# A change to a kernel

A Trainium2 kernel in raw Bass. Each change is traced through the code before it is run; then its result is given, and at the end why.

## The inputs

The reference program's inputs, by name, type and shape:

~~~text
x: float32 [8, 64, 256, 4]
x_txt: int32 [8, 77]
L0_tok_Wq_w: float32 [64, 64]
L0_tok_Wq_b: float32 [64]
L0_tok_Wk_w: float32 [64, 64]
L0_tok_Wk_b: float32 [64]
L0_tok_Wv_w: float32 [64, 64]
L0_tok_Wv_b: float32 [64]
L0_tok_w_bias: float32 [256, 256]
L0_tok_out_w: float32 [256, 256]
L0_tok_out_b: float32 [256]
L0_tok_ln_g: float32 [256]
L0_tok_ln_b: float32 [256]
L0_tok_local_mask: bool [256, 256]
L0_txt_emb_table: float32 [50257, 64]
L0_txt_conv_w: float32 [3, 64, 64]
L0_txt_conv_b: float32 [64]
L0_txt_spos0: float32 [64, 64]
L0_txt_spos1: float32 [64, 64]
L0_attn_q_proj_weight: float32 [256, 256]
L0_attn_k_proj_weight: float32 [256, 256]
L0_attn_v_proj_weight: float32 [256, 256]
L0_attn_o_proj_weight: float32 [256, 256]
L0_ffn_w_gate: int32 [768, 256]
L0_ffn_w_up: int32 [768, 256]
L0_ffn_w_down: int32 [256, 768]
~~~

## The kernel

This version passes the check below. Parts that the changes do not touch are left out, as marked.

~~~python
from contextlib import ExitStack
import numpy as np
import concourse.bass as bass
from concourse import mybir
B, F, L, H4, D = 8, 64, 256, 4, 64
MODEL = H4 * F
T = 77
S = L + T
HEADS, HD = 16, 16
HIDDEN = 768
P = 128
TILES = [(0, P), (P, P), (2 * P, T)]
KEND = [P, 2 * P, S]
QW = [S, S - P, T]
QOFF = [0, S, 2 * S - P]
PW = sum(QW)
CH = MODEL // P
HC = HIDDEN // P
SB = -(-S // 32)
EPS = 1e-5
STK_PARTS = 6
RUNS_Q = [(0, 3), (0, 2), (0, 1)]
RUNS_K = [(0, 3), (1, 2), (2, 1)]
STK = HD * STK_PARTS
MASKED = -1e30
LAST = B - 1
PAIRS = B // 2 - 1
PE_MAX_ORDER = ("r2 x0 r3 q0 o0 o1 r4 o2 r5 q1 r6 q2 r7 r8 q3 m0 d0 r9 d1 r10 d2 r11 v0 r12 v1 r13 v2 m1 f0").split()
ACT_MAX_ORDER = "x0 q0 q1 m0 q2 w0 q3 v0 v1 v2 m1 f0".split()
DVE_MAX_ORDER = "r2 r3 r4 o0 o1 r5 q0 o2 w0 r6 m0 q1 r7 r8 q2 r9 q3 r10 r11 d0 d1 r12 d2 r13 m1 f0".split()
POOL_MAX_ORDER = "w0 q0 q1 q2 q3".split()
PE_ORDER = "s0 s1 g0 u0 s2 w0 g1 u1 s3 g2 s4 u2 w1 g3 s5 u3 s6 g4 w2 u4 s7 g5 u5 r0 r1 w3".split()
ACT_ORDER = "s0 s1 t0 s2 h0 t1 s3 h1 t2 a0 s4 h2 t3 s5 a1 h3 s6 t4 a2 h4 s7 t5 h5".split()
DVE_ORDER = "a0 h0 n0 h1 h2 n1 h3 h4 n2 h5 r0 r1 n3".split()
POOL_ORDER = "s0 s1 a0 s2 h0 s3 h1 s4 h2 s5 h3 s6 p0 h4 s7 h5 p1".split()
HSCALE = 2.0 ** -4
ARENA = 13706
MIX_AVG, MIX_NORM = 5, 7
LN_STEPS = 8
HH = HEADS // 2
SM = [unit for h in (0, HH)
      for unit in [(0, h, HH, 4), (1, h, 4, 2), (1, h + 4, 4, 2)] + [(2, h + 2 * i, 2, 1) for i in range(4)]]
SMH = len(SM) // 2
def build(nc, x_mix, x_flat, tokens, pos, wkv, wq, bq, bk, bv, wbt, maskt, outw, rows3,
          emb, convw, spos, wqkv_t, wo_t, rmask, wgu, wd, out):
    f32, bf16, f16 = mybir.dt.float32, mybir.dt.bfloat16, mybir.dt.float16
    i32, u8 = mybir.dt.int32, mybir.dt.uint8
    ALU, ACT, AX = mybir.AluOpType, mybir.ActivationFunctionType, mybir.AxisListType
    ctx = ExitStack()
    with ctx:
        def sb(name, shape, dt=f32):
            return ctx.enter_context(nc.sbuf_tensor(name, shape, dt))
        def sem(name):
            return ctx.enter_context(nc.semaphore(name))
# ... lines 55 to 62 left out
        def carver():
            at = [0]
            def take(*dims, dt=f32, rows=P):
                words = int(np.prod(dims)) // (1 if dt == f32 else 2)
                part = arena[0:rows, at[0]:at[0] + words]
                at[0] += words
                assert at[0] <= ARENA
                part = part if dt == f32 else part.bitcast(dt)
                names = "abcd"[:len(dims)]
                return part.rearrange(f"p ({' '.join(names)}) -> p {' '.join(names)}", **dict(zip(names, dims)))
            return take
        early, late = carver(), carver()
# ... lines 75 to 83 left out
        selT = early(2, B // 2, T)
        wkv_sb = early(4 * F)
        wq_sb = early(P)
        bq_sb, bqh, bk_sb, ebk, ebk2, bv_sb, bvh = (early(1) for _ in range(7))
        wb_sb = early(2, L)
        wbm = early(2, L)
        ew = early(2, L)
        outw_sb = early(CH, MODEL)
        rows_sb = early(3, MODEL)
        xs = early(2, L)
        xf = early(2, MODEL)
        xfb = early(2, MODEL)
        ekv = early(2, 2, MODEL)
        tq = early(CH, L)
        sg = early(CH, L)
        rden = early(CH, L)
        yr = early(CH, L)
        yT = early(CH, L)
        hpre = early(2, MODEL)
# ... lines 103 to 125 left out
        QS, KS = ([x[:, :].rearrange("p (h t) -> p h t", h=HEADS) for x in xs2] for xs2 in (qstack, kstack))
        V = [sb(f"V{p}", [P, 3, HEADS, 32])[:, :, :, :] for p in range(2)]
# ... lines 128 to 135 left out
        OT = sb("OT", [P, 2, S])
# ... lines 137 to 157 left out
            .rearrange("p (c n) -> p c n", c=HC)
        bank = [ctx.enter_context(nc.psum_tensor(f"bank{i}", [P, 1024], f32)) for i in range(4)]
        half = [bank[0], bank[1]]
        PB = [bank[2][:, 0:512], bank[2][:, 512:1024]]
        TAIL = [(PB[0], PB[1]), (bank[0][:, 0:512], bank[0][:, 512:1024])]
        OB, MB = bank[3][:, 0:512], bank[3][:, 512:1024]
        TAIL_DOWN = [x[:, 0:MODEL] for x in (MB, OB, bank[1])]
        qk_dram = [nc.dram_tensor(f"qk_parts{p}", [2, CH, 3, P, S], bf16).ap() for p in range(2)]
        m_dram = [nc.dram_tensor(f"max_rows{p}", [2 * HH, S], bf16).ap() for p in range(2)]
        names = """loaded_tok loaded_text loaded_mixw loaded_outw loaded_wb loaded_rows loaded_attw loaded_ffw consts_ready gathered
        text_dve text_tr text_act text_mm ffw_cast mix_consts ew_ready
        x_loaded xf_loaded xfb_ready den_ready hn_ready kv_mm q_mm ek_ready tq_ready ekv_ready sg_ready nd_mm
        mixout_mm mix_avg mix_norm mix_rstd att_rstd ffn_rstd hg_ready resid_ready packed
        att_ln xt_tr xt_copied qk_mm part1 rest_ready part2 part3 v_mm v_copied stack_ones
        parts_stored stacked0 stacked1 row_max_mm row_max maxima_ready mt_tr mt_copied m_stored m_loaded0 m_loaded1
        st_mm exp_done selected pv_mm norm_steps normed oproj_mm attn_added
        ffn_ln att_applied ffn_applied fxt_tr fx_hi fx_lo gate_mm up_mm tanh_done a_ready h_ready h_hi h_lo down_mm final_ready
        out_stored held_pool held_dve held_sync held_act""".split()
        s = {n: sem(n) for n in names}
        block = ctx.enter_context(nc.Block())
        def since(n, k):
            return not isinstance(n, int) or n >= k
        def before(n, k):
            return not isinstance(n, int) or n < k
        def prep_banks(n):
            return PB if since(n, 1) else [PB[1], MB]
        @block.sync
        def _(sp):
            def load(dst, src, name):
                sp.dma_start(dst, src).then_inc(s[name], 16)
            def load_x(n):
                load(xs[:, :, :], x_mix[bass.ds(n, 1)].rearrange("a p h l -> (a p) h l"), "x_loaded")
            load_x(0)
            load(wkv_sb[:, :], wkv, "loaded_mixw")
            for dst, src in ((bk_sb, bk), (bq_sb, bq), (bv_sb, bv)):
                load(dst[:, :], src, "loaded_mixw")
            load(outw_sb[:, :, :], outw, "loaded_outw")
            load(rows_sb[:, :, :], rows3, "loaded_rows")
            weights = [[(wqkv_sb[:, :, :, :], wqkv_t, "loaded_attw"), (wo_sb[:, :, :], wo_t, "loaded_attw"),
                        (row_mask[:, :], rmask, "loaded_attw")],
                       [(stage_gu[:, 0], wgu[:, 0], "loaded_ffw")], [(stage_gu[:, 1], wgu[:, 1], "loaded_ffw")],
                       [(stage_d, wd, "loaded_ffw")]]
            def next_batch(n):
                sp.wait_ge(s["q_mm"], n)
                load_x(n)
            for n in range(1, 5):
                next_batch(n)
                for dst, src, name in weights[n - 1]:
                    load(dst, src, name)
            next_batch(5)
            next_batch(6)
            def store_parts(n, par):
                for part in range(3):
                    sp.wait_ge(s[f"part{part + 1}"], 4 * n + 4)
                    for qk, slot in enumerate((part, 2 - part)):
                        sp.dma_start(qk_dram[par][qk, :, slot].rearrange("c p t -> p c t"),
                                     parts[:, part, 2 * qk:2 * qk + 2, :]).then_inc(s["parts_stored"], 16)
            def load_stacks(n, par, reused=True):
                sp.wait_ge(s["parts_stored"], 96 * (n + 1))
                sp.sem_inc(s["held_sync"], 1)
                if reused:
                    sp.wait_ge(s["st_mm"], 16 * (n - 1))
                for qk, (dst, runs) in enumerate([(qstack[par], RUNS_Q), (kstack[par], RUNS_K)]):
                    rows = qk_dram[par][qk].rearrange("c r (i h) t -> (r i) c (h t)", i=HD)
                    r = 0
                    for first, count in runs:
                        sp.dma_start(dst[HD * r:HD * (r + count), :].rearrange("p (c w) -> p c w", c=CH),
                                     rows[HD * first:HD * (first + count)]).then_inc(s[f"stacked{par}"], 16)
                        r += count
            def max_rows(n, par, hf):
                sp.wait_ge(s["mt_copied"], 2 * n + hf + 1)
                sp.dma_start(m_dram[hf], mT[hf][:, :]).then_inc(s["m_stored"], 16)
                sp.wait_ge(s["m_stored"], 16 * (2 * n + hf + 1))
                sp.dma_start(QS[par][STK:STK + 2, HH * hf:HH * hf + HH, :],
                             m_dram[hf].rearrange("(r h) t -> r h t", r=2)).then_inc(s[f"m_loaded{hf}"], 16)
            def store_out(n):
                sp.wait_ge(s["final_ready"], 3 * n + 3)
                sp.sem_inc(s["held_sync"], 1)
                for dst, src in ((out[bass.ds(n, 1), 0:L, :].rearrange("a (t p) m -> p (a t) m", p=P),
                                  ost[:, 0:2, :]),
                                 (out[bass.ds(n, 1), L:S, :].rearrange("a p m -> (a p) m"), ost[0:T, 2, :])):
                    sp.dma_start(dst, src).then_inc(s["out_stored"], 16)
            def step(n, par):
                max_rows(n, par, 0)
                if before(n, LAST):
                    store_parts(n + 1, 1 - par)
                if since(n, 2):
                    store_out(n - 2)
                max_rows(n, par, 1)
                if before(n, LAST):
                    load_stacks(n + 1, 1 - par, since(n, 1))
            store_parts(0, 0)
            next_batch(LAST)
            load_stacks(0, 0, False)
            step(0, 0)
            step(1, 1)
            with sp.Fori(1, PAIRS) as i:
                step(2 * i, 0)
                step(2 * i + 1, 1)
            step(B - 2, 0)
            step(LAST, 1)
            store_out(B - 2)
            store_out(B - 1)
            sp.wait_ge(s["out_stored"], 32 * B)
            for hf in range(2):
                sp.wait_ge(s[f"m_loaded{hf}"], 16 * B)
        @block.gpsimd
        def _(pool):
            g = nc.gpsimd
            pool.dma_start(tok_sb[:, :], tokens).then_inc(s["loaded_tok"], 16)
            def load_xf(n):
                pool.dma_start(xf[:, :, :], x_flat[bass.ds(n, 1)].rearrange("a p t m -> (a p) t m")) \
                    .then_inc(s["xf_loaded"], 16)
            g.memset(ident[:, :], 0.0).then_inc(s["consts_ready"], 1)
            g.memset(identb[:, :], 0.0).then_inc(s["consts_ready"], 1)
            g.memset(causal[:, :], 0.0).then_inc(s["consts_ready"], 1)
            g.memset(nhalf[:, :], -0.5).then_inc(s["consts_ready"], 1)
            g.memset(one[:, :], 1.0).then_inc(s["consts_ready"], 1)
            pool.wait_ge(s["consts_ready"], 5)
            for m in (ident, identb):
                g.affine_select(out=m[:, :], in_=m[:, :], compare_op=ALU.not_equal, fill=1.0, base=0,
                                pattern=[[-1, P]], channel_multiplier=1).then_inc(s["consts_ready"], 1)
            g.affine_select(out=causal[:, :], in_=causal[:, :], compare_op=ALU.is_ge, fill=MASKED, base=0,
                            pattern=[[-1, P]], channel_multiplier=1).then_inc(s["consts_ready"], 1)
            pool.wait_ge(s["loaded_tok"], 16)
            for n in range(B):
                g.indirect_dma_start(emb_sb[:, n, :], None, emb,
                                     bass.IndirectOffsetOnAxis(tok_sb[:, n:n + 1], 0)) \
                    .then_inc(s["gathered"], 16)
            load_xf(0)
            for p in range(2):
# ... lines 289 to 293 left out
            for p in range(2):
                for b in range(2):
                    g.memset(V[p].rearrange("p t (c b j) w -> p t c b j w", b=2, j=4)[:, :, :, b, :, HD * (1 - b)],
                             1.0).then_inc(s["stack_ones"], 1)
            pool.wait_ge(s["loaded_rows"], 16)
            bias_row, gain_row, shift_row = (rows_sb[:, r:r + 1, :].to_broadcast([P, 2, MODEL]) for r in range(3))
            def residual_in(n):
                pool.wait_ge(s["xf_loaded"], 16 * (n + 1))
                if since(n, 1):
                    pool.wait_ge(s["mix_norm"], MIX_NORM * (n - 1) + 1)
                g.tensor_tensor(xfb[:, :, :], xf[:, :, :], bias_row, ALU.add).then_inc(s["xfb_ready"], 1)
                if before(n, LAST):
                    pool.wait_ge(s["xfb_ready"], n + 1)
                    pool.sem_inc(s["held_pool"], 1)
                    load_xf(n + 1)
            def inverse_root(n, counted, count, dst, src, done):
                pool.wait_ge(s[counted], count)
                g.tensor_tensor(dst[:, :], src[:, :], nhalf[:, 0:src.shape[1]], ALU.pow).then_inc(s[done], 1)
            def norm_scales(n, ln, nm, ve, rs, nb, rstd, steps=LN_STEPS):
                inverse_root(n, ln, steps * (n + 1), rs, ve, rstd)
                pool.wait_ge(s[rstd], 2 * n + 1)
                g.tensor_tensor(nb[:, :], nm[:, :], rs[:, :], ALU.mult).then_inc(s[rstd], 1)
            def mix_scales(n):
                norm_scales(n, "mix_norm", nm_m, ve_m, rs_m, nb_m, "mix_rstd", MIX_NORM)
            def gain(n):
                pool.wait_ge(s["hn_ready"], 2 * (n + 1))
                g.tensor_tensor(hg[:, :, :], hn[:, :, :], gain_row, ALU.mult).then_inc(s["hg_ready"], 1)
                pool.wait_ge(s["hg_ready"], n + 1)
                g.tensor_tensor(resid[:, bass.ds(n, 1), 0:2, :].rearrange("p a t m -> p (a t) m"), hg[:, :, :],
                                shift_row, ALU.add).then_inc(s["resid_ready"], 1)
            def att_inverse_root(n):
                norm_scales(n, "att_ln", nm_a, ve_a, rs_a, nb_a, "att_rstd")
            def third_part(n, c):
                pool.wait_ge(s["part2"], 4 * n + c + 1)
                g.tensor_tensor(parts[:, 2, c, :], rest[:, c, :], parts[:, 1, c, :], ALU.subtract) \
                    .then_inc(s["part3"], 1)
# ... lines 330 to 337 left out
            def pack(n, c):
                pool.wait_ge(s["normed"], 4 * n + 2 * c + 2)
                if since(n, 1) and c == 0:
                    pool.wait_ge(s["oproj_mm"], 3 * n)
                g.tensor_tensor(OT[:, c, :], oh[:, 2 * c, :], oh[:, 2 * c + 1, :], ALU.add) \
                    .then_inc(s["packed"], 1)
            def low_half(n, c):
                pool.wait_ge(s["h_hi"], HC * n + c + 1)
                g.tensor_tensor(hTl[:, c, :], hh[:, c % 2, :], hTh[:, c, :], ALU.subtract) \
                    .then_inc(s["h_lo"], 1)
            def ffn_inverse_root(n):
                norm_scales(n, "ffn_ln", nm_f, ve_f, rs_f, nb_f, "ffn_rstd")
            residual_in(0)
            residual_in(1)
            mix_scales(0)
            def mix_step(n):
                gain(n - 2)
                residual_in(n)
                mix_scales(n - 1)
            mix_step(2)
            att_inverse_root(0)
            mix_step(3)
            mix_step(4)
            for c in range(4):
                third_part(0, c)
            for n in range(5, B):
                mix_step(n)
            gain(LAST - 1)
            att_inverse_root(1)
            mix_scales(LAST)
            gain(LAST)
            def step(n):
                for item in POOL_MAX_ORDER:
                    kind, k = item[0], int(item[1])
                    if kind == "w" and since(n, 1):
                        ffn_inverse_root(n - 1)
                    elif kind == "q" and before(n, LAST):
                        if k == 0:
                            pool.wait_ge(s["parts_stored"], 96 * (n + 1))
                        third_part(n + 1, k)
                for item in POOL_ORDER:
                    kind, k = item[0], int(item[1])
                    if kind == "s":
                        keep_past(n, k)
                    elif kind == "p":
                        pack(n, k)
                    elif kind == "a" and before(n, LAST - 1):
                        att_inverse_root(n + 2)
                    elif kind == "h" and since(n, 1):
                        low_half(n - 1, k)
# ... lines 388 to 397 left out
        def _(act):
            a = nc.scalar
            act.dma_start(wq_sb[:, :], wq).then_inc(s["loaded_mixw"], 16)
            act.dma_start(wb_sb[:, :, :], wbt).then_inc(s["loaded_wb"], 16)
            act.dma_start(mask_sb[:, :, :], maskt).then_inc(s["loaded_wb"], 16)
            act.dma_start(pos_sb[:, :], pos).then_inc(s["loaded_text"], 16)
            act.dma_start(conv_sb[:, :, :], convw).then_inc(s["loaded_text"], 16)
            for b in range(2):
                act.dma_start(spos_sb[F * b:F * b + F, :, :], spos).then_inc(s["loaded_text"], 16)
            act.wait_ge(s["loaded_mixw"], 80)
            a.activation(ebk[:, :], bk_sb[:, :], ACT.Exp).then_inc(s["ew_ready"], 1)
            a.mul(bqh[:, :], bq_sb[:, :], 0.5).then_inc(s["ew_ready"], 1)
            act.wait_ge(s["mix_consts"], 1)
            a.activation(ew[:, :, :], wbm[:, :, :], ACT.Exp).then_inc(s["ew_ready"], 1)
            act.wait_ge(s["ew_ready"], 3)
            a.mul(ebk2[:, :], ebk[:, :], 2.0).then_inc(s["ew_ready"], 1)
            def key_exps(n):
                for t in range(2):
                    act.wait_ge(s["kv_mm"], 2 * n + t + 1)
                    if since(n, 1) and t == 0:
                        act.wait_ge(s["nd_mm"], 2 * n)
                    kv = half[0][:, 512 * t:512 * t + 512].rearrange("p (h w) -> p h w", h=2)
                    a.activation(ekv[:, t, 1, :].rearrange("p (h w) -> p h w", h=2), kv[:, :, 0:P], ACT.Exp) \
                        .then_inc(s["ek_ready"], 1)
            def query_gate(n):
                act.wait_ge(s["q_mm"], n + 1)
                if since(n, 1):
                    act.wait_ge(s["sg_ready"], n)
                a.activation(tq[:, :, :], PB[0].rearrange("p (c l) -> p c l", c=CH), ACT.Tanh, scale=0.5,
                             bias=bqh[:, 0:1]).then_inc(s["tq_ready"], 1)
                act.wait_ge(s["tq_ready"], n + 1)
                if since(n, 1):
                    act.wait_ge(s["mix_avg"], MIX_AVG * n)
                a.activation(sg[:, :, :], tq[:, :, :], ACT.Identity, bias=one[:, 0:1]).then_inc(s["sg_ready"], 1)
            def denominators(n):
                for c in range(CH):
                    act.wait_ge(s["nd_mm"], 2 * n + c + 1)
                    if since(n, 1) and c == 0:
                        act.wait_ge(s["mix_avg"], MIX_AVG * n)
                    a.activation(rden[:, c, :], half[1][:, 512 * c + L:512 * c + 2 * L], ACT.Copy,
                                 scale=ebk2[:, 0:1]).then_inc(s["den_ready"], 1)
            def mix_apply(n):
                act.wait_ge(s["mix_rstd"], 2 * (n + 1))
                if since(n, 1):
                    act.wait_ge(s["hg_ready"], n)
                for t in range(2):
                    a.activation(hn[:, t, :], hpre[:, t, :], ACT.Identity, bias=nb_m[:, t:t + 1],
                                 scale=rs_m[:, t:t + 1]).then_inc(s["hn_ready"], 1)
            def mix_step(n):
                denominators(n)
                key_exps(n + 1)
                if since(n, 2):
                    mix_apply(n - 2)
                query_gate(n + 1)
            act.wait_ge(s["consts_ready"], 8)
            def cast_ffn_weights(k):
                act.wait_ge(s["loaded_ffw"], 48)
                dst, src = ((wgu_sb[:, 0], stage_gu[:, 0]), (wgu_sb[:, 1], stage_gu[:, 1]), (wd_sb[:, :, :], stage_d))[k]
                a.copy(dst, src).then_inc(s["ffw_cast"], 1)
# ... lines 457 to 463 left out
            def xt_copy(n):
                act.wait_ge(s["xt_tr"], n + 1)
                if since(n, 1):
                    act.wait_ge(s["v_mm"], 3 * n)
                for c in range(CH):
                    a.copy(xlnT[:, c, :], prep_banks(n)[c][:, 0:S]).then_inc(s["xt_copied"], 1)
            def first_parts(n, c):
                act.wait_ge(s["qk_mm"], 4 * n + c + 1)
                if since(n, 1) and c == 0:
                    act.wait_ge(s["parts_stored"], 96 * n)
                a.copy(parts[:, 0, c, :], prep_banks(n)[c % 2][:, 0:S]).then_inc(s["part1"], 1)
            def second_parts(n, c):
                act.wait_ge(s["rest_ready"], 4 * n + c + 1)
                a.copy(parts[:, 1, c, :], rest[:, c, :]).then_inc(s["part2"], 1)
            def v_copy(n, par, t):
                r = TILES[t][1]
                act.wait_ge(s["v_mm"], 3 * n + t + 1)
                if since(n, 2) and t == 0:
                    act.wait_ge(s["pv_mm"], 4 * (n - 1))
                for b in range(2):
                    a.copy(V[par].rearrange("p t (c b j) w -> p t c b j w", b=2, j=4)
                           [0:r, t, :, b, :, HD * b:HD * b + HD],
                           prep_banks(n)[t % 2][0:r, 0:MODEL].rearrange("p (c b j w) -> p c b j w", c=2, b=2, j=4)[:, :, b]) \
                        .then_inc(s["v_copied"], 1)
            def chunk(n, c):
                first_parts(n, c)
                second_parts(n, c)
            def mt_copy(n, hf):
                act.wait_ge(s["mt_tr"], 2 * n + hf + 1)
                if since(n, 1):
                    act.wait_ge(s["m_stored"], 16 * (2 * n + hf - 1))
                a.copy(mT[hf][:, :], OB[0:2 * HH, :].bitcast(bf16)[:, 0:S]).then_inc(s["mt_copied"], 1)
            def norm_apply(n, tiles, rs, nb, rstd, applied, dst):
                act.wait_ge(s[rstd], 2 * n + 2)
                act.sem_inc(s["held_act"], 1)
                for t in tiles:
                    a.activation(dst[:, t, :], resid[:, bass.ds(n, 1), t, :].rearrange("p a m -> p (a m)"),
                                 ACT.Identity, bias=nb[:, t:t + 1], scale=rs[:, t:t + 1]).then_inc(s[applied], 1)
            def att_apply(n, tiles=range(3)):
                if since(n, 1):
                    act.wait_ge(s["xt_tr"], n)
                norm_apply(n, tiles, rs_a, nb_a, "att_rstd", "att_applied", xln)
            def ffn_apply(n):
                if since(n, 1):
                    act.wait_ge(s["fxt_tr"], n)
                norm_apply(n, range(3), rs_f, nb_f, "ffn_rstd", "ffn_applied", xlnf)
# ... lines 510 to 518 left out
            def fx_high(n):
                act.wait_ge(s["fxt_tr"], n + 1)
                if since(n, 1):
                    act.wait_ge(s["up_mm"], HC * n)
                a.copy(xfh[:, :, :], bank[2][:, :].rearrange("p (c w) -> p c w", c=2)[:, :, 0:S]) \
                    .then_inc(s["fx_hi"], 1)
            def gate_tanh(n, c, src=PB[0]):
                act.wait_ge(s["gate_mm"], HC * n + c + 1)
                if since(n, 1) or c >= 2:
                    act.wait_ge(s["a_ready"], HC * n + c - 1)
                a.activation(tg[:, c % 2, :], src[:, 0:S], ACT.Tanh, scale=0.5 / 127.0).then_inc(s["tanh_done"], 1)
            def h_high(n, c):
                act.wait_ge(s["h_ready"], HC * n + c + 1)
                if since(n, 1) and c == 0:
                    act.wait_ge(s["down_mm"], 3 * n)
                a.copy(hTh[:, c, :], hh[:, c % 2, :]).then_inc(s["h_hi"], 1)
            def step(n, par):
                for item in ACT_MAX_ORDER:
                    kind, k = item[0], int(item[1])
                    if kind == "m":
                        mt_copy(n, k)
                    elif kind in "xqv" and before(n, LAST):
                        if kind == "x":
                            xt_copy(n + 1)
                        elif kind == "q":
                            chunk(n + 1, k)
                        else:
                            v_copy(n + 1, 1 - par, k)
                    elif kind in "wf" and since(n, 1):
                        (ffn_apply if kind == "w" else fx_high)(n - 1)
                for item in ACT_ORDER:
                    kind, k = item[0], int(item[1])
                    if kind == "s":
                        exps(n, k)
                    elif kind == "a" and before(n, LAST - 1):
                        att_apply(n + 2, (k,))
                    elif kind in "th" and since(n, 1):
                        (gate_tanh if kind == "t" else h_high)(n - 1, k)
# ... lines 557 to 571 left out
            act.wait_ge(s["stack_ones"], 8)
            denominators(6)
            v_copy(0, 0, 0)
            key_exps(7)
            v_copy(0, 0, 1)
            mix_apply(4)
            v_copy(0, 0, 2)
            query_gate(7)
            cast_ffn_weights(0)
            denominators(7)
            mix_apply(5)
            cast_ffn_weights(1)
            cast_ffn_weights(2)
            mix_apply(6)
            att_apply(1)
            mix_apply(7)
            act.wait_ge(s["ffw_cast"], 3)
            step(0, 0)
            step(1, 1)
            with act.Fori(1, PAIRS) as i:
                step(2 * i, 0)
                step(2 * i + 1, 1)
            step(B - 2, 0)
            step(LAST, 1)
# ... lines 596 to 603 left out
        def _(dve):
# ... lines 605 to 607 left out
            v.memset(xcT[F:F + 1, :, :], 1.0).then_inc(s["text_dve"], 1)
            dve.wait_ge(s["loaded_wb"], 32)
            v.tensor_tensor(wbm[:, :, :], wb_sb[:, :, :], mask_sb[:, :, :], ALU.mult).then_inc(s["mix_consts"], 1)
            xe = resid[0:T, :, 2, 0:F]
            x1 = resid[0:T, :, 2, 2 * F:3 * F]
            def text_embed():
                dve.wait_ge(s["loaded_text"], 64)
                dve.wait_ge(s["gathered"], 16 * B)
                dve.wait_ge(s["text_dve"], 3)
                v.scalar_tensor_tensor(out=xe, in0=emb_sb[:, :, :], scalar=float(F) ** 0.5,
                                       in1=pos_sb[:, :].unsqueeze(1).to_broadcast([T, B, F]),
                                       op0=ALU.mult, op1=ALU.add).then_inc(s["text_dve"], 1)
            def text_columns():
                dve.wait_ge(s["text_tr"], 1)
                for k, b in enumerate((PB[1], MB)):
                    v.tensor_copy(xcT[0:F, 4 * k:4 * k + 4, 2:T + 2],
                                  b[0:F, 0:4 * T].rearrange("p (b t) -> p b t", b=4)) \
                        .then_inc(s["text_dve"], 1)
            def text_softmax_in():
                dve.wait_ge(s["text_mm"], 1)
                v.tensor_copy(x1, PB[1][0:T, :].rearrange("p (n f) -> p n f", n=B)).then_inc(s["text_dve"], 1)
                dve.wait_ge(s["text_dve"], 7)
                v.tensor_reduce(smx[:, 0, :], xe, axis=AX.X, op=ALU.max).then_inc(s["text_dve"], 1)
# ... lines 631 to 645 left out
            def text_selectors():
                for k, b in enumerate((PB[1], MB)):
                    dve.wait_ge(s["text_tr"], 2 + k)
                    v.tensor_copy(selT[:, k, :, :], b[:, 0:4 * T].rearrange("p (b t) -> p b t", b=4)) \
                        .then_inc(s["text_dve"], 1)
            def text_positions():
                for odd, bank_ in enumerate((PB[1], MB)):
                    dve.wait_ge(s["text_mm"], 2 + odd)
                    v.tensor_copy(resid[0:T, :, 2, :].rearrange("p (m o) (k w f) -> p o k m w f", o=2, k=2, w=2)
                                  [:, odd, :, :, 1, :],
                                  bank_[0:T, :].rearrange("p (k m f) -> p k m f", k=2, m=B // 2)) \
                        .then_inc(s["text_dve"], 1)
            def mix_kv(n, t):
                dve.wait_ge(s["ek_ready"], 2 * n + t + 1)
                kv = half[0][:, 512 * t:512 * t + 512].rearrange("p (h w) -> p h w", h=2)
                v.tensor_tensor(ekv[:, t, 0, :].rearrange("p (h w) -> p h w", h=2),
                                ekv[:, t, 1, :].rearrange("p (h w) -> p h w", h=2), kv[:, :, P:2 * P],
                                ALU.mult).then_inc(s["ekv_ready"], 1)
            def mix_divide(n, c):
                dve.wait_ge(s["den_ready"], 2 * n + c + 1)
                v.reciprocal(rden[:, c, :], rden[:, c, :]).then_inc(s["mix_avg"], 1)
            def mix_average(n, c):
                dve.wait_ge(s["mix_avg"], MIX_AVG * n + 2 * c + 1)
                v.scalar_tensor_tensor(out=yr[:, c, :], in0=rden[:, c, :], scalar=ebk[:, 0:1],
                                       in1=half[1][:, 512 * c:512 * c + L],
                                       op0=ALU.mult, op1=ALU.mult).then_inc(s["mix_avg"], 1)
            def mix_gate(n):
                dve.wait_ge(s["mix_avg"], MIX_AVG * n + 4)
                dve.wait_ge(s["sg_ready"], n + 1)
                if since(n, 1):
                    dve.wait_ge(s["mixout_mm"], n)
                v.scalar_tensor_tensor(out=yT[:, :, :], in0=yr[:, :, :], scalar=bvh[:, 0:1], in1=sg[:, :, :],
                                       op0=ALU.add, op1=ALU.mult).then_inc(s["mix_avg"], 1)
            def mix_norm(n):
                dve.wait_ge(s["mixout_mm"], n + 1)
                dve.wait_ge(s["xfb_ready"], n + 1)
                if since(n, 1):
                    dve.wait_ge(s["hn_ready"], 2 * n)
                v.tensor_tensor(hpre[:, :, :], OB.rearrange("p (t m) -> p t m", t=2), xfb[:, :, :], ALU.add) \
                    .then_inc(s["mix_norm"], 1)
                dve.wait_ge(s["mix_norm"], MIX_NORM * n + 1)
                for t in range(2):
                    v.bn_stats(st_m[:, t, :], hpre[:, t, :]).then_inc(s["mix_norm"], 1)
                dve.wait_ge(s["mix_norm"], MIX_NORM * n + 3)
                dve.sem_inc(s["held_dve"], 1)
                for t in range(2):
                    v.bn_aggr(mv_m[:, t, :], st_m[:, t, :]).then_inc(s["mix_norm"], 1)
                dve.wait_ge(s["mix_norm"], MIX_NORM * n + 5)
                v.tensor_scalar(nm_m[:, :], mv_m[:, :, 0], -1.0, None, ALU.mult).then_inc(s["mix_norm"], 1)
                v.tensor_scalar(ve_m[:, :], mv_m[:, :, 1], EPS, None, ALU.add).then_inc(s["mix_norm"], 1)
            dve.wait_ge(s["loaded_mixw"], 80)
            v.tensor_scalar(bvh[:, :], bv_sb[:, :], 0.5, None, ALU.mult).then_inc(s["mix_consts"], 1)
            v.memset(mx[:, :, :], 0.0).then_inc(s["mix_consts"], 1)
            v.memset(MB[:, S:32 * SB], 1.0).then_inc(s["mix_consts"], 1)
            dve.wait_ge(s["mix_consts"], 4)
            dve.wait_ge(s["ew_ready"], 4)
            def mix_step(n, text_first=None, text_last=None):
                for c in range(CH):
                    mix_divide(n, c)
                    if before(n, LAST):
                        mix_kv(n + 1, c)
                    mix_average(n, c)
                mix_gate(n)
                if text_first:
                    text_first()
                if since(n, 1):
                    mix_norm(n - 1)
                if text_last:
                    text_last()
# ... lines 715 to 721 left out
            def norm_stats(n, name, stats, mv, nm, ve):
# ... lines 723 to 732 left out
                v.tensor_scalar(ve[:, :], mv[:, :, 1], EPS, None, ALU.add).then_inc(s[name], 1)
            def att_stats(n):
                dve.wait_ge(s["resid_ready"], n + 1)
                dve.sem_inc(s["held_dve"], 1)
                if since(n, 1):
                    dve.wait_ge(s["att_applied"], 3 * n)
                dve.sem_inc(s["held_dve"], 1)
                norm_stats(n, "att_ln", st_a, mv_a, nm_a, ve_a)
            def take_rest(n, c):
                dve.wait_ge(s["part1"], 4 * n + c + 1)
                if since(n, 1):
                    dve.wait_ge(s["part3"], 4 * n + c - 3)
                v.tensor_tensor(rest[:, c, :], prep_banks(n)[c % 2][:, 0:S], parts[:, 0, c, :], ALU.subtract) \
                    .then_inc(s["rest_ready"], 1)
            def row_max(n, u):
                t, h0, nh, per = SM[u]
                rows = TILES[t][1]
                dve.wait_ge(s["row_max_mm"], len(SM) * n + u + 1)
                src = half[u % 2][0:rows, :].rearrange("p (h w) -> p h w", h=nh)[:, :, 0:KEND[t]]
                v.tensor_reduce(mx[0:rows, t, h0:h0 + nh], src, axis=AX.X, op=ALU.max).then_inc(s["row_max"], 1)
# ... lines 753 to 761 left out
            def add_attention(n, t):
                rows = TILES[t][1]
                dve.wait_ge(s["oproj_mm"], 3 * n + (2 if t < 2 else 3))
                src = (MB[:, 0:MODEL], MB[:, MODEL:2 * MODEL], OB[:, 0:MODEL])[t]
                r = resid[0:rows, bass.ds(n, 1), t, :].rearrange("p a m -> p (a m)")
                v.tensor_tensor(r, r, src[0:rows, :], ALU.add).then_inc(s["attn_added"], 1)
# ... lines 768 to 782 left out
            def ffn_stats(n):
                dve.wait_ge(s["attn_added"], 3 * n + 3)
                dve.sem_inc(s["held_dve"], 1)
                if since(n, 1):
                    dve.wait_ge(s["ffn_applied"], 3 * n)
                dve.sem_inc(s["held_dve"], 1)
                norm_stats(n, "ffn_ln", st_f, mv_f, nm_f, ve_f)
            def fx_low(n):
                dve.wait_ge(s["fx_hi"], n + 1)
                if since(n, 1):
                    dve.wait_ge(s["up_mm"], HC * n)
                v.tensor_tensor(xfl[:, :, :], bank[2][:, :].rearrange("p (c w) -> p c w", c=2)[:, :, 0:S],
                                xfh[:, :, :], ALU.subtract).then_inc(s["fx_lo"], 1)
# ... lines 796 to 814 left out
            def step(n):
                for item in DVE_MAX_ORDER:
                    kind, k = item[0], int(item[1:])
                    if kind == "r":
                        row_max(n, k)
                    elif kind == "m":
                        split_max(n, k)
                    elif kind == "q" and before(n, LAST):
                        take_rest(n + 1, k)
                    elif kind == "o" and since(n, 1):
                        add_attention(n - 1, k)
                    elif kind == "w" and since(n, 1):
                        ffn_stats(n - 1)
                    elif kind == "f" and since(n, 1):
                        fx_low(n - 1)
                    elif kind == "d" and since(n, 2):
                        finish(n - 2, k)
                for item in DVE_ORDER:
                    kind, k = item[0], int(item[1])
                    if kind == "n":
                        normalise(n, k)
                    elif kind == "r" and before(n, LAST):
                        row_max(n + 1, k)
                    elif kind == "a" and before(n, LAST - 1):
                        att_stats(n + 2)
                    elif kind == "h" and since(n, 1):
                        hidden(n - 1, k)
            def text_out():
                text_positions()
                dve.wait_ge(s["text_dve"], 18)
                att_stats(0)
            mix_step(3, None, text_out)
            def rests(c0):
                take_rest(0, c0)
                take_rest(0, c0 + 1)
            mix_step(4, lambda: rests(0))
            mix_step(5, lambda: rests(2))
            mix_step(6)
            mix_step(LAST)
            row_max(0, 0)
            row_max(0, 1)
            att_stats(1)
            mix_norm(LAST)
            dve.wait_ge(s["loaded_attw"], 48)
            step(0)
            step(1)
            with dve.Fori(2, B - 2) as n:
                step(n)
            step(B - 2)
            step(LAST)
            for t in range(3):
# ... lines 866 to 875 left out
        def _(pe):
            mm, tr = nc.tensor.matmul, nc.tensor.transpose
            def text_transpose():
                pe.wait_ge(s["consts_ready"], 8)
                pe.wait_ge(s["text_dve"], 4)
                for n in range(B):
                    last = tr((PB[1], MB)[n // 4][0:F, T * (n % 4):T * (n % 4) + T], resid[0:T, n, 2, 0:F], ident[0:T, 0:T])
                last.then_inc(s["text_tr"], 1)
            def text_convolve():
                pe.wait_ge(s["loaded_text"], 64)
                pe.wait_ge(s["text_dve"], 6)
                for n in range(B):
                    for tap in range(3):
                        last = mm(PB[1][0:T, n * F:(n + 1) * F], xcT[:, n, tap:tap + T], conv_sb[:, tap, :],
                                  start=(tap == 0), stop=(tap == 2))
                last.then_inc(s["text_mm"], 1)
            def text_transpose_selectors():
                pe.wait_ge(s["text_dve"], 14)
                for k, b in enumerate((PB[1], MB)):
                    for m in range(B // 2):
                        last = tr(b[:, T * m:T * m + T], selx[:, k, 2 * m:2 * m + 2, :].rearrange("p n f -> p (n f)"),
                                  ident[0:T, 0:T])
                    last.then_inc(s["text_tr"], 1)
            def text_soft_positions():
                pe.wait_ge(s["text_dve"], 16)
                for odd, bank_ in enumerate((PB[1], MB)):
                    r0 = F * odd
                    for k in range(2):
                        for m in range(B // 2):
                            o = F * (B // 2 * k + m)
                            last = mm(bank_[0:T, o:o + F], selT[r0:r0 + F, k, m, :], spos_sb[r0:r0 + F, k, :],
                                      start=True, stop=True)
                    last.then_inc(s["text_mm"], 1)
            def key_value(n):
                pe.wait_ge(s["x_loaded"], 16 * (n + 1))
                for t in range(2):
                    if since(n, 1):
                        pe.wait_ge(s["ekv_ready"], 2 * n)
                    for h in range(2):
                        last = mm(half[0][:, 512 * t + 256 * h:512 * t + 256 * h + 256],
                                  xs[:, h, P * t:P * t + P], wkv_sb[:, :], start=True, stop=True)
                    last.then_inc(s["kv_mm"], 1)
            def queries(n):
                if since(n, 1):
                    pe.wait_ge(s["tq_ready"], n)
                for h in range(2):
                    last = mm(PB[0][:, L * h:L * h + L], wq_sb[:, :], xs[:, h, :], start=True, stop=True)
                last.then_inc(s["q_mm"], 1)
            def averages(n):
                pe.wait_ge(s["ekv_ready"], 2 * n + 2)
                for c in range(CH):
                    if since(n, 1):
                        pe.wait_ge(s["mix_avg"], MIX_AVG * (n - 1) + 2 * c + 2)
                    for nd in range(2):
                        for t in range(2):
                            last = mm(half[1][:, 512 * c + L * nd:512 * c + L * nd + L],
                                      ekv[:, t, nd, P * c:P * c + P], ew[:, t, :], start=(t == 0), stop=(t == 1))
                    last.then_inc(s["nd_mm"], 1)
            def mix_project(n):
                pe.wait_ge(s["mix_avg"], MIX_AVG * (n + 1))
                if since(n, 1):
                    pe.wait_ge(s["mix_norm"], MIX_NORM * (n - 1) + 1)
                for t in range(2):
                    for c in range(CH):
                        last = mm(OB[:, MODEL * t:MODEL * t + MODEL], yT[:, c, P * t:P * t + P], outw_sb[:, c, :],
                                  start=(c == 0), stop=(c == CH - 1))
                last.then_inc(s["mixout_mm"], 1)
            def mix_step(n):
                averages(n)
                key_value(n + 1)
                if since(n, 1):
                    mix_project(n - 1)
                queries(n + 1)
            pe.wait_ge(s["loaded_mixw"], 80)
            key_value(0)
            queries(0)
            pe.wait_ge(s["ew_ready"], 4)
            mix_step(0)
            pe.wait_ge(s["loaded_outw"], 16)
            text_transpose()
            mix_step(1)
            text_convolve()
            mix_step(2)
            text_transpose_selectors()
            def transpose_tokens(src, name, banks=PB):
                for t, (t0, rows) in enumerate(TILES):
                    for c in range(CH):
                        last = tr(banks[c][:, t0:t0 + rows], src[0:rows, t, P * c:P * c + P], ident[0:rows, 0:rows])
                last.then_inc(s[name], 1)
            def att_transpose(n):
# ... lines 966 to 970 left out
                if not since(n, 2):
                    pe.wait_ge(s["text_dve"], 18)
                    pe.wait_ge(s["tq_ready"], B if n == 1 else 1)
                transpose_tokens(xln, "xt_tr", prep_banks(n))
            def query_key(n, c):
# ... lines 976 to 1057 left out
            def ffn_transpose(n):
                pe.wait_ge(s["ffn_applied"], 3 * (n + 1))
                if not before(n, LAST):
                    pe.wait_ge(s["h_ready"], HC * n)
                else:
                    pe.wait_ge(s["v_copied"], 6 * B if isinstance(n, int) and n == B - 2 else 6 * (n + 3))
                transpose_tokens(xlnf, "fxt_tr")
            def ffn_product(n, c, gu, dst):
                for kc in range(CH):
                    for x in (xfh, xfl):
                        last = mm(dst[:, 0:S], wgu_sb[:, gu, kc, P * c:P * c + P], x[:, kc, :],
                                  start=(kc == 0 and x is xfh), stop=(kc == CH - 1 and x is xfl))
                last.then_inc(s[("gate_mm", "up_mm")[gu]], 1)
            def gate(n, c):
                if c == 0:
                    pe.wait_ge(s["fx_lo"], n + 1)
                else:
                    pe.wait_ge(s["a_ready"], HC * n + c)
                ffn_product(n, c, 0, PB[0])
            def up(n, c):
                if c:
                    pe.wait_ge(s["h_ready"], HC * n + c)
                ffn_product(n, c, 1, PB[1])
            def down_products(dst, t, c):
                t0, rows = TILES[t]
                for x in (hTh, hTl):
                    last = mm(dst[0:rows, :], x[:, c, t0:t0 + rows], wd_sb[:, c, :],
                              start=(c == 0 and x is hTh), stop=(c == HC - 1 and x is hTl))
                return last
# ... lines 1087 to 1097 left out
            def stacks_loaded(par, turns):
                pe.wait_ge(s[f"stacked{par}"], 16 * (len(RUNS_Q) + len(RUNS_K)) * turns)
            def step(n, par, next_turns):
                for item in PE_MAX_ORDER:
                    kind, k = item[0], int(item[1:])
                    if kind == "r":
                        scores_for_max(n, par, k)
                    elif kind == "m":
                        transpose_max(n, k)
                    elif kind in "xqv" and before(n, LAST):
                        if kind == "x":
                            att_transpose(n + 1)
                        elif kind == "q":
                            query_key(n + 1, k)
                        else:
                            values(n + 1, k)
                    elif kind == "o" and since(n, 1):
                        out_project(n - 1, k)
                    elif kind == "f" and since(n, 1):
                        ffn_transpose(n - 1)
                    elif kind == "d" and since(n, 2):
                        down(n - 2, k)
                for item in PE_ORDER:
                    kind, k = item[0], int(item[1])
                    if kind == "s":
                        if k in (0, 4):
                            pe.wait_ge(s[f"m_loaded{k // 4}"], 16 * (n + 1))
                        scores_transposed(n, par, k)
                    elif kind == "w":
                        weighted_values(n, par, k)
                    elif kind == "r" and before(n, LAST):
                        if k == 0:
                            stacks_loaded(1 - par, next_turns)
                        scores_for_max(n + 1, 1 - par, k)
                    elif kind in "gu" and since(n, 1):
                        (gate if kind == "g" else up)(n - 1, k)
# ... lines 1134 to 1199 left out
def kernel(**inputs):
# ... lines 1201 to 1205 left out
    def halves(w):
        return w.T.reshape(-1, P, w.shape[0]).transpose(1, 0, 2)
    def two_heads(*ws):
        top = [m for w in ws for m in (w.T, z)]
        low = [m for w in ws for m in (z, w.T)]
        return np.concatenate([np.concatenate(top, 1), np.concatenate(low, 1)], 0)
    def by_column(w):
        return w.reshape(CH, HH, HD, MODEL).transpose(0, 2, 1, 3).reshape(MODEL, MODEL)
    def column(b):
        return np.concatenate([b, b]).reshape(P, 1)
# ... lines 1216 to 1225 left out
        x_mix=xm.transpose(0, 3, 1, 2).reshape(B, 2, 2, F, L).transpose(0, 2, 3, 1, 4).reshape(B, P, 2, L),
        x_flat=xm.transpose(0, 2, 3, 1).reshape(B, 2, P, MODEL).transpose(0, 2, 1, 3),
        tokens=x["x_txt"].T, pos=pos,
        wkv=two_heads(x["L0_tok_Wk_w"], x["L0_tok_Wv_w"]), wq=two_heads(x["L0_tok_Wq_w"]),
# ... lines 1230 to 1244 left out
    for name, a in arrays.items():
# ... lines 1246 to 1248 left out
        args.append(nc.dram_tensor(f"in_{name}", a.shape, dt, kind="ExternalInput").ap())
    args.append(nc.dram_tensor("out", (B, S, MODEL), mb.dt.float32, kind="ExternalOutput").ap())
# ... lines 1251 to 1254 left out
~~~

## The check

Each version is built for the chip and then run in the instruction-level simulator with its race detector on. The run must end, and the outputs must be finite and agree with the reference within bounds. A version can fail by a data race, a semaphore race, a deadlock, NaN or inf, wrong values, a read of memory that it has not written, or a refusal by the build. The simulator fills memory that was never written with NaN and refuses most reads of bytes that still belong to an earlier tile.

## Change 1, to the kernel above

~~~diff
--- before.py
+++ after.py
@@ -34,7 +34,7 @@
 DVE_ORDER = "a0 h0 n0 h1 h2 n1 h3 h4 n2 h5 r0 r1 n3".split()
 POOL_ORDER = "s0 s1 a0 s2 h0 s3 h1 s4 h2 s5 h3 s6 p0 h4 s7 h5 p1".split()
 HSCALE = 2.0 ** -4
-ARENA = 13706
+ARENA = 14218
 MIX_AVG, MIX_NORM = 5, 7
 LN_STEPS = 8
 HH = HEADS // 2
@@ -90,7 +90,7 @@
         ew = early(2, L)
         outw_sb = early(CH, MODEL)
         rows_sb = early(3, MODEL)
-        xs = early(2, L)
+        xs = early(2, 2, L)
         xf = early(2, MODEL)
         xfb = early(2, MODEL)
         ekv = early(2, 2, MODEL)
@@ -164,9 +164,9 @@
         TAIL_DOWN = [x[:, 0:MODEL] for x in (MB, OB, bank[1])]
         qk_dram = [nc.dram_tensor(f"qk_parts{p}", [2, CH, 3, P, S], bf16).ap() for p in range(2)]
         m_dram = [nc.dram_tensor(f"max_rows{p}", [2 * HH, S], bf16).ap() for p in range(2)]
-        names = """loaded_tok loaded_text loaded_mixw loaded_outw loaded_wb loaded_rows loaded_attw loaded_ffw consts_ready gathered
+        names = """loaded_tok loaded_text loaded_wkv loaded_mixw loaded_outw loaded_wb loaded_rows loaded_attw loaded_ffw consts_ready gathered
         text_dve text_tr text_act text_mm ffw_cast mix_consts ew_ready
-        x_loaded xf_loaded xfb_ready den_ready hn_ready kv_mm q_mm ek_ready tq_ready ekv_ready sg_ready nd_mm
+        x_loaded0 x_loaded1 xf_loaded xfb_ready den_ready hn_ready kv_mm q_mm ek_ready tq_ready ekv_ready sg_ready nd_mm
         mixout_mm mix_avg mix_norm mix_rstd att_rstd ffn_rstd hg_ready resid_ready packed
         att_ln xt_tr xt_copied qk_mm part1 rest_ready part2 part3 v_mm v_copied stack_ones
         parts_stored stacked0 stacked1 row_max_mm row_max maxima_ready mt_tr mt_copied m_stored m_loaded0 m_loaded1
@@ -186,9 +186,9 @@
             def load(dst, src, name):
                 sp.dma_start(dst, src).then_inc(s[name], 16)
             def load_x(n):
-                load(xs[:, :, :], x_mix[bass.ds(n, 1)].rearrange("a p h l -> (a p) h l"), "x_loaded")
+                load(xs[:, n % 2, :, :], x_mix[bass.ds(n, 1)].rearrange("a p h l -> (a p) h l"), f"x_loaded{n % 2}")
+            load(wkv_sb[:, :], wkv, "loaded_wkv")
             load_x(0)
-            load(wkv_sb[:, :], wkv, "loaded_mixw")
             for dst, src in ((bk_sb, bk), (bq_sb, bq), (bv_sb, bv)):
                 load(dst[:, :], src, "loaded_mixw")
             load(outw_sb[:, :, :], outw, "loaded_outw")
@@ -198,14 +198,15 @@
                        [(stage_gu[:, 0], wgu[:, 0], "loaded_ffw")], [(stage_gu[:, 1], wgu[:, 1], "loaded_ffw")],
                        [(stage_d, wd, "loaded_ffw")]]
             def next_batch(n):
-                sp.wait_ge(s["q_mm"], n)
+                if n > 1:
+                    sp.wait_ge(s["q_mm"], n - 1)
                 load_x(n)
             for n in range(1, 5):
                 next_batch(n)
                 for dst, src, name in weights[n - 1]:
                     load(dst, src, name)
-            next_batch(5)
-            next_batch(6)
+            for n in range(5, B):
+                next_batch(n)
             def store_parts(n, par):
                 for part in range(3):
                     sp.wait_ge(s[f"part{part + 1}"], 4 * n + 4)
@@ -247,7 +248,6 @@
                 if before(n, LAST):
                     load_stacks(n + 1, 1 - par, since(n, 1))
             store_parts(0, 0)
-            next_batch(LAST)
             load_stacks(0, 0, False)
             step(0, 0)
             step(1, 1)
@@ -360,10 +360,11 @@
             mix_step(4)
             for c in range(4):
                 third_part(0, c)
-            for n in range(5, B):
-                mix_step(n)
+            mix_step(5)
+            mix_step(6)
+            att_inverse_root(1)
+            mix_step(LAST)
             gain(LAST - 1)
-            att_inverse_root(1)
             mix_scales(LAST)
             gain(LAST)
             def step(n):
@@ -404,7 +405,7 @@
             act.dma_start(conv_sb[:, :, :], convw).then_inc(s["loaded_text"], 16)
             for b in range(2):
                 act.dma_start(spos_sb[F * b:F * b + F, :, :], spos).then_inc(s["loaded_text"], 16)
-            act.wait_ge(s["loaded_mixw"], 80)
+            act.wait_ge(s["loaded_mixw"], 64)
             a.activation(ebk[:, :], bk_sb[:, :], ACT.Exp).then_inc(s["ew_ready"], 1)
             a.mul(bqh[:, :], bq_sb[:, :], 0.5).then_inc(s["ew_ready"], 1)
             act.wait_ge(s["mix_consts"], 1)
@@ -578,12 +579,12 @@
             v_copy(0, 0, 2)
             query_gate(7)
             cast_ffn_weights(0)
+            att_apply(1)
             denominators(7)
             mix_apply(5)
             cast_ffn_weights(1)
             cast_ffn_weights(2)
             mix_apply(6)
-            att_apply(1)
             mix_apply(7)
             act.wait_ge(s["ffw_cast"], 3)
             step(0, 0)
@@ -693,7 +694,7 @@
                 dve.wait_ge(s["mix_norm"], MIX_NORM * n + 5)
                 v.tensor_scalar(nm_m[:, :], mv_m[:, :, 0], -1.0, None, ALU.mult).then_inc(s["mix_norm"], 1)
                 v.tensor_scalar(ve_m[:, :], mv_m[:, :, 1], EPS, None, ALU.add).then_inc(s["mix_norm"], 1)
-            dve.wait_ge(s["loaded_mixw"], 80)
+            dve.wait_ge(s["loaded_mixw"], 64)
             v.tensor_scalar(bvh[:, :], bv_sb[:, :], 0.5, None, ALU.mult).then_inc(s["mix_consts"], 1)
             v.memset(mx[:, :, :], 0.0).then_inc(s["mix_consts"], 1)
             v.memset(MB[:, S:32 * SB], 1.0).then_inc(s["mix_consts"], 1)
@@ -849,11 +850,10 @@
                 take_rest(0, c0 + 1)
             mix_step(4, lambda: rests(0))
             mix_step(5, lambda: rests(2))
-            mix_step(6)
+            mix_step(6, lambda: att_stats(1))
             mix_step(LAST)
             row_max(0, 0)
             row_max(0, 1)
-            att_stats(1)
             mix_norm(LAST)
             dve.wait_ge(s["loaded_attw"], 48)
             step(0)
@@ -907,19 +907,19 @@
                                       start=True, stop=True)
                     last.then_inc(s["text_mm"], 1)
             def key_value(n):
-                pe.wait_ge(s["x_loaded"], 16 * (n + 1))
+                pe.wait_ge(s[f"x_loaded{n % 2}"], 16 * (n // 2 + 1))
                 for t in range(2):
                     if since(n, 1):
                         pe.wait_ge(s["ekv_ready"], 2 * n)
                     for h in range(2):
                         last = mm(half[0][:, 512 * t + 256 * h:512 * t + 256 * h + 256],
-                                  xs[:, h, P * t:P * t + P], wkv_sb[:, :], start=True, stop=True)
+                                  xs[:, n % 2, h, P * t:P * t + P], wkv_sb[:, :], start=True, stop=True)
                     last.then_inc(s["kv_mm"], 1)
             def queries(n):
                 if since(n, 1):
                     pe.wait_ge(s["tq_ready"], n)
                 for h in range(2):
-                    last = mm(PB[0][:, L * h:L * h + L], wq_sb[:, :], xs[:, h, :], start=True, stop=True)
+                    last = mm(PB[0][:, L * h:L * h + L], wq_sb[:, :], xs[:, n % 2, h, :], start=True, stop=True)
                 last.then_inc(s["q_mm"], 1)
             def averages(n):
                 pe.wait_ge(s["ekv_ready"], 2 * n + 2)
@@ -946,8 +946,9 @@
                 if since(n, 1):
                     mix_project(n - 1)
                 queries(n + 1)
-            pe.wait_ge(s["loaded_mixw"], 80)
+            pe.wait_ge(s["loaded_wkv"], 16)
             key_value(0)
+            pe.wait_ge(s["loaded_mixw"], 64)
             queries(0)
             pe.wait_ge(s["ew_ready"], 4)
             mix_step(0)
~~~

### Trace

1. The diff in order.
   - `ARENA` goes from 13706 to 14218 words, and `xs` from (2, L) to (2, 2, L).
   - `loaded_wkv` is new, and `x_loaded` splits into `x_loaded0/1`.
   - `load_x` targets slot `n % 2`; wkv is loaded first on its own semaphore.
   - `next_batch` waits `q_mm >= n - 1`, with no wait at n = 1. Batches 5 to 7 all load before `store_parts(0, 0)`.
   - Pool runs `att_inverse_root(1)` between `mix_step(6)` and `mix_step(7)`.
   - ACT waits `loaded_mixw` 64, and `att_apply(1)` moves ahead of `denominators(7)`.
   - DVE waits 64, and `att_stats(1)` runs inside `mix_step(6)` after `mix_gate(6)`.
   - PE uses slot `n % 2` and per-parity waits. It waits `loaded_wkv` before `key_value(0)` and `loaded_mixw` 64 before `queries(0)`.

2. Counts on the split load semaphores. `loaded_mixw` receives bk, bq and bv from SP and wq from ACT: 4 x 16 = 64. All three waits (ACT, DVE, PE) ask for exactly 64, so each of these DMAs must land in full. `loaded_wkv` gets one increment of 16. The only printed reader of `wkv_sb` is `key_value`, and batch 0 sits behind `pe.wait_ge(s["loaded_wkv"], 16)`. `wq_sb` is read first in `queries(0)`, after the 64.

3. Can a load overwrite a slot still being read? Load n goes to slot n % 2, last read by batch n-2.
   - n = 1: slot 1 is fresh.
   - n = 2: the wait is `q_mm >= 1`, so `queries(0)` is complete. `key_value(0)` precedes it on PE, and the Trainium skill's TensorE page says matmuls complete in program order.
   - n = 4: `q_mm >= 3`, batch 2 done. n = 7: `q_mm >= 6`, batch 5 done.
   
   Each load waits for exactly the right reader.

4. Can a wait on `x_loaded0/1` be met by other increments? Batch 0 waits x_loaded0 at 16, batch 2 at 32, batch 6 at 64; batch 1 waits x_loaded1 at 16, batch 7 at 16*(3+1) = 64. Two loads can now be in flight. The skill's DMA page warns that two DMAs sharing a semaphore can fill each other's count. Here adjacent batches use different semaphores. Load 2 is issued only after `q_mm >= 1`, which PE reaches after its wait for load 0. Load 7 follows `q_mm >= 6`, after PE consumed load 5. One load per semaphore is in flight, so the counts are unambiguous. `queries(n)` relies on `key_value(n)`, which precedes it on PE and has done the wait.

5. Shapes. `xs[:, n % 2, :, :]` is [P, 2, L], matching the "(a p) h l" source. The stationary operand `xs[:, n % 2, h, P*t:P*t+P]` is [128, 128], and the moving operand is [128, 256]. Every n reaching `load_x` and `key_value` in printed code is a Python integer, so `n % 2`, `n // 2` and the f-string are plain values.

6. Arena. `xs` adds 2*256 = 512 words, and 14218 - 13706 = 512, so the carver's assertion keeps its margin. Early buffers after `xs` move up 2 KiB. `late` carves the same arena, but its allocations are among the omitted lines, as is part of `early`. Whether a late buffer now meets a different early one with no ordering between them cannot be read here. The whole SBUF total cannot be formed either. Two more semaphores bring the printed names to roughly ninety.

7. Does SP lose an ordering that others used? `weights[0]` is now issued without `q_mm >= 1`; stage_gu halves follow `q_mm` 1 and 2, and stage_d follows 3. The destinations' definitions are partly omitted, so any aliasing with text buffers is unseen. The FFN stages stay live until `cast_ffn_weights`, near the end of the preparation, which rules out their sharing space with buffers refilled midway. `load_stacks(0, 0)` lost the preceding `q_mm >= 7`, but its source is still protected by `parts_stored` 96. No printed read needs the dropped wait.

8. SP progress. Waiting for `q_mm >= 6` before storing parts 0 needs `queries(5)` on PE. No mixing instruction waits on `parts_stored`: `first_parts` does so only from n = 1. The SP move makes no cycle.

9. Does `att_stats(1)` inside DVE `mix_step(6)` stall? It needs `resid_ready >= 2`, given by Pool `gain(1)` in `mix_step(3)`, and `att_applied >= 3`, from `att_apply(0)`. That ACT call lies in omitted lines, but `v_copy(0, 0, 0)` and `take_rest(0, ...)` depend on batch 0's normalised tokens, so it must come earlier. Text rows were finished before `att_stats(0)`, after `text_dve` 18. Its inputs exist by then.

10. Cycle test around ACT `att_apply(1)`, which needs `att_rstd >= 4` and `xt_tr >= 1`.
    - Pool must first finish `mix_step(6)`. `gain(4)` needs `hn_ready` 10, from `mix_apply(4)`, before `att_apply(1)` on ACT.
    - `residual_in(6)` needs `mix_norm` 36 and `mix_scales(5)` needs 42, both from DVE `mix_norm(5)`, directly after `att_stats(1)`.
    - `mix_norm(5)` needs `mixout_mm` 6, `xfb_ready` 6 and `hn_ready` 10. `mix_project(5)` needs `mix_avg` 30. None needs ACT beyond `mix_apply(4)`.
    - DVE's earlier part of step 6 needs `denominators(6)` and `key_exps(7)`, both earlier on ACT.
    - Pool `att_inverse_root(1)` then needs `att_ln` 16, already supplied.
    
    ACT is released. `denominators(7)` follows and frees DVE `mix_step(7)`. Pool's `gain(5)` needs `hn_ready` 12 from `mix_apply(5)`, which needs `mix_rstd` 12, done in `mix_scales(5)`. No engine waits on its own later work.

11. Scratch reuse in the moved normalisation. `nm_a`/`ve_a` are rewritten after `att_applied >= 3`; that implies Pool and ACT consumed batch 0's values. `rs_a`/`nb_a` are rewritten after `att_ln` 16, downstream of the same wait. `xln` is rewritten after `xt_tr >= 1`, the transpose of batch 0. `att_stats(2)` waits `att_applied` 6. In the mixing chain `mix_norm(6)` still waits `hn_ready` 12, so `nm_m` and `hpre` remain protected.

12. PSUM. No bank assignment changes. `queries` still waits `tq_ready`, `key_value` still waits `ekv_ready`, and `att_transpose(1)` keeps its printed `tq_ready` B wait before using PB[0].

13. Weighing. The riskiest new access is the prefetch into `xs` slot `n % 2` while the other batch is read; `sp.wait_ge(s["q_mm"], n - 1)` closes it. The remaining doubts are hidden: arena overlays shifted by 512 words, earlier weight destinations, and total space. The printed lines show counts and order that agree, so the forecast is a pass.

Verdict before the run: it passes the check (chance of passing: 80 in 100).

### Result

The version passed the check.

## Why change 1 passed

A near version failed with a semaphore race:

~~~text
SemaphoreRace: SP (I-64) increments semaphore 117:x_loaded from 32 to 48 and is not ordered after PE (I-3781)'s wait for it >= 32, which can be met by SP (I-59) (incremented it to 32) and also by this update: on hardware the wait may pass after either.
~~~

From that version to this one (the hunks that bear on the fault; 7 others are left out):

~~~diff
--- before.py
+++ after.py
@@ -165,7 +165,7 @@
         qk_dram = [nc.dram_tensor(f"qk_parts{p}", [2, CH, 3, P, S], bf16).ap() for p in range(2)]
         m_dram = [nc.dram_tensor(f"max_rows{p}", [2 * HH, S], bf16).ap() for p in range(2)]
-        names = """loaded_tok loaded_text loaded_mixw loaded_outw loaded_wb loaded_rows loaded_attw loaded_ffw consts_ready gathered
+        names = """loaded_tok loaded_text loaded_wkv loaded_mixw loaded_outw loaded_wb loaded_rows loaded_attw loaded_ffw consts_ready gathered
         text_dve text_tr text_act text_mm ffw_cast mix_consts ew_ready
-        x_loaded xf_loaded xfb_ready den_ready hn_ready kv_mm q_mm ek_ready tq_ready ekv_ready sg_ready nd_mm
+        x_loaded0 x_loaded1 xf_loaded xfb_ready den_ready hn_ready kv_mm q_mm ek_ready tq_ready ekv_ready sg_ready nd_mm
         mixout_mm mix_avg mix_norm mix_rstd att_rstd ffn_rstd hg_ready resid_ready packed
         att_ln xt_tr xt_copied qk_mm part1 rest_ready part2 part3 v_mm v_copied stack_ones
@@ -187,7 +187,7 @@
                 sp.dma_start(dst, src).then_inc(s[name], 16)
             def load_x(n):
-                load(xs[:, n % 2, :, :], x_mix[bass.ds(n, 1)].rearrange("a p h l -> (a p) h l"), "x_loaded")
+                load(xs[:, n % 2, :, :], x_mix[bass.ds(n, 1)].rearrange("a p h l -> (a p) h l"), f"x_loaded{n % 2}")
+            load(wkv_sb[:, :], wkv, "loaded_wkv")
             load_x(0)
-            load(wkv_sb[:, :], wkv, "loaded_mixw")
             for dst, src in ((bk_sb, bk), (bq_sb, bq), (bv_sb, bv)):
                 load(dst[:, :], src, "loaded_mixw")
@@ -908,5 +908,5 @@
                     last.then_inc(s["text_mm"], 1)
             def key_value(n):
-                pe.wait_ge(s["x_loaded"], 16 * (n + 1))
+                pe.wait_ge(s[f"x_loaded{n % 2}"], 16 * (n // 2 + 1))
                 for t in range(2):
                     if since(n, 1):
~~~

The easiest place to break is the prefetch. Load n now waits only for `q_mm >= n - 1`, so load 1 can still be in flight when load 2 is issued after `queries(0)`.

The near version already had two `xs` slots, but both loads incremented one `x_loaded`. PE waits there for 32 before batch 1. SP I-59 brings the count to 32, and I-64, the third increment and so load 2, takes it from 32 to 48 with nothing ordering it after that wait or after the increments that the wait counted. The message states that either could satisfy the wait. The skill's DMA page explains why: engines finish independently, so two in-flight DMAs on one semaphore can fill each other's count.

This version uses `f"x_loaded{n % 2}"` in the load and `16 * (n // 2 + 1)` in `key_value`. On `x_loaded0`, load 2 raises 16 to 32, but SP issues it only after `q_mm >= 1`. PE produces that after passing its wait for 16. Load 3 likewise waits for `q_mm >= 2`, after PE's wait for load 1. The same `q_mm` wait protects the slot's old bytes, because `queries(n - 2)` is the last reader.

The kernel before the change had one slot and one semaphore, but `sp.wait_ge(s["q_mm"], n)` kept each load behind the previous batch's reads.

The trace in hindsight. Step 4 decided the semaphore question and step 3 the slot question. Step 4 asked about two loads in flight and closed it with the parity split and the `q_mm` wait; the parity split is the printed difference from the near version that removes the race. Step 13 named only the slot overwrite as the riskiest access, although the near run failed on the count. Recounts agree: `loaded_mixw` reaches 64, batch 7 waits for 64, and `mix_norm` 36 and 42 are right. Steps 6, 7, 9 and 12 touched left-out lines: arena overlays, weight destinations, `att_apply(0)` and part of `att_transpose`. Step 7's claim about the FFN stages was inference. The result settles these doubts for the simulator; no chip run is shown.

To carry over. When a single-buffered load becomes a prefetch into two slots, check that each increment of a DMA semaphore that a wait does not count is ordered after that wait or after the increments that it counts, as well as that the slot's last reader has finished.
